# A change to a kernel

A Trainium2 kernel in raw Bass. Each change is traced through the code before it is run; then its result is given, and at the end why.

## The inputs

The reference program's inputs, by name, type and shape:

~~~text
x: float32 [64, 64, 128]
ctx_1024: float32 [64, 64, 128]
L0_attn_w_qkv: float32 [384, 128]
L0_attn_w_out: float32 [128, 128]
L0_xattn_q_w: float32 [128, 128]
L0_xattn_q_b: float32 [128]
L0_xattn_k_w: float32 [128, 128]
L0_xattn_k_b: float32 [128]
L0_xattn_v_w: float32 [128, 128]
L0_xattn_v_b: float32 [128]
L0_xattn_o_w: float32 [128, 128]
L0_xattn_o_b: float32 [128]
L0_ffn_router_w: float32 [128, 8]
L0_ffn_w1: float32 [8, 128, 128]
L0_ffn_w2: float32 [8, 128, 128]
L0_ffn_shared_gate_up: float32 [128, 256]
L0_ffn_shared_down: float32 [128, 128]
L0_ffn_shared_gate_w: float32 [128, 1]
~~~

## The kernel

This version passes the check below. Parts that the changes do not touch are left out, as marked.

~~~python
from contextlib import ExitStack
import numpy as np
import concourse.bass as bass
from concourse import mybir
ALU = mybir.AluOpType
ACT = mybir.ActivationFunctionType
F32 = mybir.dt.float32
F16 = mybir.dt.float16
BF16 = mybir.dt.bfloat16
AX_X = mybir.AxisListType.X
P = 128
D = 128
H, DH, S = 16, 8, 64
TOKENS = 64 * S
TILES = 4
G = TILES * P
NG = TOKENS // G
E = 8
PAIRS = H // 2
# ... lines 20 to 23 left out
W_SCALE = 256.0
# ... lines 25 to 27 left out
W_GATE, W_UP = W_1 + E, W_1 + E + 1
W_2 = W_UP + 1
W_DOWN = W_2 + E
W_OA = W_DOWN + 1
W_OB = W_OA + 4
NW = W_OB + 4
NW16 = W_UP + 1
# ... lines 35 to 43 stand in the diff
        def sb(name, shape, dt=F32):
            return ctx.enter_context(nc.sbuf_tensor(name, shape, dt))
        def sem(name):
            return ctx.enter_context(nc.semaphore(name))
        w = sb("w", [P, NW, D])
# ... lines 49 to 55 stand in the diff
        masks = sb("masks", [P, 4, S], BF16)
        den_ones = sb("den_ones", [P, 8, 32])
# ... lines 58 to 61 left out
        seg = sb("seg", [P, TILES, E])
        xt = sb("xt", [P, G])
        ct = sb("ct", [P, G])
        xn = sb("xn", [P, TILES, D])
        xt16, ct16 = sb("xt16", [P, 2, G], F16), sb("ct16", [P, 2, G], F16)
# ... lines 67 to 71 left out
        v_block = {a: sb("v_block" + a, [P, TILES, PAIRS, 32]) for a in "AB"}
# ... lines 73 to 85 left out
        mean_var = sb("mean_var", [P, TILES, 2])
        rstd = sb("rstd", [P, TILES])
        veps = sb("veps", [P, TILES])
        eps = sb("eps", [P, TILES])
        x1 = sb("x1", [P, TILES, D])
        x1b = sb("x1b", [P, TILES, D])
# ... lines 92 to 94 left out
        x3 = sb("x3", [P, TILES, D])
        logit = sb("logit", [P, TILES, E + 1])
        top = sb("top", [P, TILES, 8])
        small = [sb(f"small{k}", [P, TILES, E]) for k in range(6)]
        col = [sb(f"col{k}", [P, TILES]) for k in range(4)]
        gate = sb("gate", [P, TILES, E + 1])
        act_h = sb("act_h", [P, 2, G])
        sh_h = sb("sh_h", [P, G])
        moe_sum = sb("moe_sum", [P, TILES, D])
        bank = [ctx.enter_context(nc.psum_tensor(f"bank{i}", [P, 512], F32)) for i in range(BANKS)]
        scratch = {a: nc.dram_tensor("split_" + a, [4, P, G], F16).ap() for a in "AB"}
        score_bank, t_bank = bank[0:2], bank[2:4]
        ctx_bank, y_bank, den_bank, side_bank = bank[4], bank[5], bank[6], bank[7]
        expert_bank = bank[4:6]
        def per_attention(name):
# ... lines 110 to 119 stand in the diff
        xt_in, ct_in, xn_in, stored = sem("xt_in"), sem("ct_in"), sem("xn_in"), sem("stored")
        q_written, k_written = per_attention("q_written"), per_attention("k_written")
        v_written, v_placed = per_attention("v_written"), per_attention("v_placed")
# ... lines 123 to 125 left out
        roped_ready, rope_sum_ready = sem("roped_ready"), sem("rope_sum_ready")
# ... lines 127 to 131 left out
        ctx_written, ctx_kept = per_attention("ctx_written"), per_attention("ctx_kept")
# ... lines 133 to 138 left out
        res_ready, rstd_ready, normed = ({a: sem(name + a) for a in norms}
                                         for name in ("res_ready", "rstd_ready", "normed"))
        stats_ready, var_ready = ({a: sem(name + a) for a in norms} for name in ("stats_ready", "var_ready"))
        veps_ready = {a: sem("veps_ready" + a) for a in norms}
        biased = sem("biased")
        logits_written, logit_ready, exp_ready = sem("logits_written"), sem("logit_ready"), sem("exp_ready")
# ... lines 145 to 151 stand in the diff
            step(0, a=True, b=False, c=False, nxt=True)
            step(1, a=True, b=True, c=False, nxt=True)
            with eng.Fori(2, NG - 1) as n:
                step(n, a=True, b=True, c=True, nxt=True)
            step(NG - 1, a=True, b=True, c=True, nxt=False)
            step(NG, a=False, b=True, c=True, nxt=False)
            step(NG + 1, a=False, b=False, c=True, nxt=False)
        @block.sync
        def _(sp):
            sp.dma_start(xt[:], x_t[0]).then_inc(first_in, 16)
            sp.dma_start(w[:, 0:W_QB], weights[:, 0:W_QB]).then_inc(first_in, 16)
            sp.dma_start(ident[:], c_ident).then_inc(first_in, 16)
# ... lines 164 to 170 stand in the diff
                sp.dma_start(xn[:], x[0]).then_inc(xn_in, 16)
            def expert_loads():
                sp.dma_start(rw[:], router).then_inc(experts_in, 16)
                sp.dma_start(w[:, W_1:W_OA], weights[:, W_1:W_OA]).then_inc(experts_in, 16)
            def carry(n):
                if not isinstance(n, int):
                    sp.sem_inc(carried, 1)
            def stack_rows(a, part):
                base, order, rows, done = ((0, (0, 0, 1), q_rows, scores_stacked) if part == "q" else
                                           (2, (0, 1, 0), k_rows, t_stacked))
                for s, hl in enumerate(order):
                    src = scratch[a][base + hl].rearrange("(g r) t -> r g t", g=4)
                    sp.dma_start(rows[a][32 * s:32 * s + 32], src).then_inc(done[a], 16)
            def stack_blocks(a, part):
                base, order, blocks, done = ((0, (0, 0, 1), q_block, t_stacked) if part == "q" else
                                             (2, (0, 1, 0), k_block, scores_stacked))
                for s, hl in enumerate(order):
                    src = scratch[a][base + hl].rearrange("(g r) t -> r g t", g=4)
                    for r in range(4):
                        sp.dma_start(blocks[a][32 * s + 8 * r:32 * s + 8 * r + 8, :, r, :],
                                     src[8 * r:8 * r + 8]).then_inc(done[a], 16)
# ... lines 192 to 199 left out
            def step(n, a, b, c, nxt):
# ... lines 201 to 245 left out
                if nxt:
# ... lines 247 to 250 left out
                    carry(n)
                    sp.dma_start(ct[:], ctx_t[n + 1]).then_inc(ct_in, 16)
                if a:
                    sp.wait_ge(split_ready["B"], 2 * n + 2)
                    carry(n)
                    spill("B", "q")
                    sp.wait_ge(spilled["B"], 32 * n + 32)
# ... lines 258 to 263 stand in the diff
            spill("A", "k")
            sp.wait_ge(zeroed["A"], ZERO_FILLS)
# ... lines 266 to 268 left out
            other_loads()
            stack_rows("A", "k")
# ... lines 271 to 277 stand in the diff
            pool.memset(half_neg[:], -0.5).then_inc(pool_const, 1)
            pool.memset(eps[:], EPS).then_inc(pool_const, 1)
            pool.memset(seg[:], 1.0).then_inc(pool_const, 1)
            pool.wait_ge(pool_const, 3)
            pool.memset(seg[:, :, 0:1], 0.0).then_inc(pool_const, 1)
# ... lines 283 to 289 stand in the diff
                    .then_inc(rope_sum_ready, 1)
                pool.wait_ge(rope_sum_ready, 2 * n + k)
                pool.wait_ge(hi_ready["B"], 2 * n + k)
                pool.tensor_tensor(split[part + "B"][:, 1, :], rope_sum[:], split[part + "B"][:, 0, :],
                                   ALU.subtract).then_inc(split_ready["B"], 1)
            def inverse_root(n, j):
                pool.wait_ge(var_ready[j], 4 * n + 4)
# ... lines 297 to 305 stand in the diff
                if nxt:
                    pool.wait_ge(xt_hi, n + 2)
                    pool.tensor_tensor(xt16[:, 1, :], xt[:], xt16[:, 0, :], ALU.subtract).then_inc(xt_split, 1)
                if a:
                    pool.wait_ge(ct_hi, n + 1)
                    pool.tensor_tensor(ct16[:, 1, :], ct[:], ct16[:, 0, :], ALU.subtract).then_inc(ct_split, 1)
                if not b and not c:
                    pool.wait_ge(loaded, 16 * N_LOADS)
# ... lines 314 to 319 left out
                    pool.wait_ge(res_ready["B"], m + 1)
                if a:
# ... lines 322 to 333 stand in the diff
                pe.matmul(dst, weights16[:, 0, slot, :], moving16[:, 0, :], start=True, stop=False)
                pe.matmul(dst, weights16[:, 0, slot, :], moving16[:, 1, :], start=False, stop=False)
                return pe.matmul(dst, weights16[:, 1, slot, :], moving16[:, 0, :], start=False, stop=True)
            def project(slot, moving):
                return three_products(side_bank[:, :], w16, slot, moving)
            def project_rows(dst, source16, moving16):
                width = moving16[0].shape[-1]
                for t in range(TILES):
# ... lines 342 to 345 left out
                    mm = pe.matmul(out, source16[:, 1, tokens], moving16[0], start=False, stop=True)
# ... lines 347 to 349 left out
            def turn(dst, source):
                for t in range(TILES):
                    mm = pe.transpose(dst[:, t * P:(t + 1) * P], source(t), ident[:])
                return mm
            def half_scores(dst, t, half, a, rows, blocks, mask):
# ... lines 355 to 359 left out
                for gg in range(2):
                    g = 2 * half + gg
                    for b in range(2):
                        lo = t * P + 64 * b
                        mm = pe.matmul(dst[64 * b:64 * b + 64, gg * 256:gg * 256 + 256],
# ... lines 365 to 373 left out
            def turn_maxima(n, a):
                pe.wait_ge(max_ready[a], 8 * n + 8)
                for t in range(TILES):
                    mm = pe.transpose(side_bank[0:H, t * P:(t + 1) * P], neg_max[a][:, t, :], ident[:])
# ... lines 378 to 405 left out
            def spread_sums(n, a, u):
# ... lines 407 to 410 left out
                for k in range(4):
                    for part in (inv_hi, inv_lo):
                        mm = pe.matmul(y_bank[:, k * P:(k + 1) * P], spread[:, 4 * u + k, :], part[:],
                                       start=(part is inv_hi), stop=(part is inv_lo))
                mm.then_inc(spread_written[a], 1)
            def out_project(n, a, slot):
                pe.wait_ge(ctx_s_ready[a], 2 * n + 2)
                for t in range(TILES):
                    for i in range(2):
                        for b in range(2):
                            mm = pe.matmul(y_bank[64 * b:64 * b + 64, t * P:(t + 1) * P],
# ... lines 422 to 424 left out
            def expert(n, e):
                if e < E:
                    pe.wait_ge(silu_ready, (E + 1) * n + e + 1)
                    source = act_h[:, e % 2, :]
                else:
                    pe.wait_ge(sh_ready, n + 1)
                    source = sh_h[:]
                if e == 0:
                    pe.wait_ge(ctx_kept["B"], 2 * n + 2)
                elif e == 1:
                    pe.wait_ge(res_ready["B"], n + 1)
                elif e < 6:
                    pe.wait_ge(expert_added, (E + 1) * n + e - 1)
                elif e < 8:
                    pe.wait_ge(expert_added, (E + 1) * n + e)
                out_bank = expert_bank[e % 2 if e < 7 else e - 7]
                for t in range(TILES):
                    mm = pe.matmul(out_bank[:, t * P:(t + 1) * P], source[:, t * P:(t + 1) * P],
                                   w[:, W_2 + e, :], start=True, stop=True)
                mm.then_inc(expert_written, 1)
            def hidden(n, e):
                if e >= 2:
                    pe.wait_ge(silu_ready, (E + 1) * n + e - 1)
                three_products(t_bank[e % 2][:, :], w16, W_1 + e, x2t16).then_inc(h_written, 1)
            def up(n):
                pe.wait_ge(silu_ready, (E + 1) * n + E)
                three_products(t_bank[1][:, :], w16, W_UP, x2t16).then_inc(up_written, 1)
            def step(n, a, b, c, nxt):
                m, k = n - 1, n - 2
# ... lines 454 to 465 stand in the diff
                        pe.wait_ge(max_ready["A"], 8 * n + 8)
                    scores(m, "B", 0)
                if nxt:
# ... lines 469 to 477 stand in the diff
                    expert(k, 2)
                    hidden(k, 4)
                if nxt:
                    pe.wait_ge(split_ready["A"], 2 * n + 3)
                    project(W_KA, xt16).then_inc(k_written["A"], 1)
# ... lines 483 to 499 left out
                if a:
                    pe.wait_ge(t_stacked["A"], STACK * n + STACK)
                    if c:
                        pe.wait_ge(silu_ready, (E + 1) * k + 6)
# ... lines 504 to 521 left out
                if b:
                    if a:
                        pe.wait_ge(probs_ready["A"], 8 * n + 8)
                    elif c:
                        pe.wait_ge(expert_added, (E + 1) * k + 6)
# ... lines 527 to 532 left out
                if b:
                    t_scores(m, "B", 1)
                    if a:
                        pe.wait_ge(ctx_kept["A"], 2 * n + 2)
                        pe.wait_ge(inv_step["A"], 2 * n + 1)
                    context(m, "B", 0)
# ... lines 539 to 544 stand in the diff
                    context(m, "B", 1)
                if a:
# ... lines 547 to 554 left out
                if a:
                    pe.wait_ge(roped_ready, 4 * n + 2)
                    project_v(W_VB, ct16).then_inc(v_written["B"], 1)
                if c:
                    if b:
# ... lines 560 to 565 stand in the diff
                    spread_sums(m, "B", 0)
                if a:
# ... lines 568 to 576 stand in the diff
                    pe.wait_ge(v_placed["B"], 2 * n + 2)
# ... lines 578 to 584 stand in the diff
                        pe.wait_ge(max_ready["B"], 8 * m + 8)
                    else:
                        pe.wait_ge(max_ready["A"], 8 * n + 8)
                    scores(n + 1, "A", 0)
                if a:
                    pe.wait_ge(roped_ready, 4 * n + 3)
# ... lines 591 to 598 stand in the diff
                    expert(k, 7)
                if nxt:
                    scores(n + 1, "A", 2)
                if c:
                    if b:
                        pe.wait_ge(res_ready["B"], m + 1)
                    expert(k, 8)
                if nxt:
                    pe.wait_ge(roped_ready, 4 * n + 4)
                    project_v(W_VA, xt16).then_inc(v_written["A"], 1)
                if b:
                    pe.wait_ge(normed["B"], m + 1)
# ... lines 611 to 613 left out
                if b:
# ... lines 615 to 617 left out
                    project_rows(den_bank, x2t16, (rw16[:, 0, :], rw16[:, 1, :])).then_inc(logits_written, 1)
                if c:
                    pe.wait_ge(expert_added, (E + 1) * k + E + 1)
# ... lines 621 to 623 left out
            project(W_QA, xt16).then_inc(q_written["A"], 1)
            pe.wait_ge(split_ready["A"], 1)
            project(W_KA, xt16).then_inc(k_written["A"], 1)
            pe.wait_ge(split_ready["A"], 2)
            project_v(W_VA, xt16).then_inc(v_written["A"], 1)
            pe.wait_ge(v_placed["A"], 2)
            pe.wait_ge(zeroed["A"], ZERO_FILLS)
            pe.wait_ge(scores_stacked["A"], STACK)
            for t in range(TILES):
# ... lines 633 to 646 stand in the diff
                for half in range(2):
                    act.wait_ge(t_written[a], 8 * n + 2 * t + half + 1)
                    act.activation(probs[:, t % 2, half * 512:half * 512 + 512], t_bank[half][:, :],
                                   ACT.Exp, scale=SCALE).then_inc(probs_ready[a], 1)
            def keep_context(n, a, u):
                act.wait_ge(ctx_written[a], 2 * n + u + 1)
                act.copy(ctx_raw[a][:, 2 * u:2 * u + 2, :].rearrange("p t c -> p (t c)"), ctx_bank[:, :])\
                   .then_inc(ctx_kept[a], 1)
            def load_table(function):
                act.activation(warm[:], half_neg[:, 0:1], function).then_inc(warm_written, 1)
            def silu(n, e):
                act.wait_ge(h_written, (E + 1) * n + e + 1)
                if e >= 2:
                    act.wait_ge(expert_written, (E + 1) * n + e - 1)
                act.activation(act_h[:, e % 2, :], t_bank[e % 2][:, :], ACT.Silu,
                               scale=1 / W_SCALE).then_inc(silu_ready, 1)
            def step(n, a, b, c, nxt):
                m, k = n - 1, n - 2
                if nxt:
                    act.wait_ge(v_written["A"], n + 1)
                    if not isinstance(n, int):
                        act.sem_inc(carried_act, 1)
                    act.dma_start(xt[:], x_t[n + 1]).then_inc(xt_in, 16)
                if c:
                    silu(k, 0)
                if a:
                    act.wait_ge(max_turned["A"], n + 1)
                    maxima("A")
                if nxt:
                    act.wait_ge(xt_in, 16 * n + 16)
                    act.copy(xt16[:, 0, :], xt[:]).then_inc(xt_hi, 1)
                if c:
                    silu(k, 1)
                if nxt:
                    act.wait_ge(spilled["A"], 32 * n + 32)
                    act.wait_ge(q_written["A"], n + 2)
                    hi_part("q")
                if c:
                    silu(k, 2)
                    silu(k, 3)
                if a:
                    act.wait_ge(ct_in, 16 * n + 16)
                    if b:
                        act.wait_ge(v_written["B"], n)
                    act.copy(ct16[:, 0, :], ct[:]).then_inc(ct_hi, 1)
                if nxt:
                    act.wait_ge(k_written["A"], n + 2)
                    hi_part("k")
                if c:
                    silu(k, 4)
                    silu(k, 5)
# ... lines 698 to 702 left out
                    exps(n, "A", 0)
                    exps(n, "A", 1)
                    act.wait_ge(probs_used["A"], 4 * n + 1)
                    exps(n, "A", 2)
                    keep_context(n, "A", 0)
                    act.wait_ge(probs_used["A"], 4 * n + 2)
                    exps(n, "A", 3)
# ... lines 710 to 712 left out
                    exps(m, "B", 0)
# ... lines 714 to 718 left out
                    exps(m, "B", 1)
                if b:
                    act.wait_ge(probs_used["B"], 4 * m + 1)
                    exps(m, "B", 2)
                if a:
# ... lines 724 to 726 left out
                    act.copy(split["kB"][:, 0, :], rope_sum[:]).then_inc(hi_ready["B"], 1)
                if b:
                    keep_context(m, "B", 0)
                    act.wait_ge(probs_used["B"], 4 * m + 2)
                    exps(m, "B", 3)
                    if c:
                        load_table(ACT.Silu)
                    keep_context(m, "B", 1)
                if c:
                    silu(k, 6)
                    silu(k, 7)
# ... lines 738 to 755 stand in the diff
            act.wait_ge(first_in, 48)
            weight_hi(W_QA, W_QB)
            act.copy(xt16[:, 0, :], xt[:]).then_inc(xt_hi, 1)
            act.wait_ge(q_written["A"], 1)
# ... lines 760 to 765 stand in the diff
            weight_hi(W_1, NW16)
            act.activation(rw16[:, 0, :], rw[:], ACT.Copy, scale=W_SCALE).then_inc(w_hi_ready, 1)
            steps(step, act)
        @block.vector
        def _(dve):
            def lo_part(part):
                buf = split[part + "A"]
# ... lines 773 to 796 stand in the diff
                    dve.wait_ge(scores_written[a], 8 * n + 2 * t + half + 1)
                    dve.tensor_reduce(
                        neg_max[a][:, t, :].rearrange("p (r g) -> p g r", r=4)[:, 2 * half:2 * half + 2, :],
                        score_bank[half][:, :].rearrange("p (g r k) -> p g r k", g=2, k=S),
                        AX_X, ALU.max, negate=True).then_inc(max_ready[a], 1)
            def inverse_sums(n, a):
                dve.wait_ge(probs_used[a], 4 * n + 4)
                dve.reciprocal(inv_den[:], den_bank[:, 0:P]).then_inc(inv_step[a], 1)
                dve.wait_ge(inv_step[a], 2 * n + 1)
                dve.tensor_tensor(inv_own[:], inv_den[:], own_head[:], ALU.mult).then_inc(inv_step[a], 1)
# ... lines 807 to 809 left out
                dve.tensor_tensor(inv_lo[:], inv_own[:], inv_hi[:], ALU.subtract).then_inc(inv_ready[a], 1)
            def normalise(n, a, u):
                tiles = slice(2 * u, 2 * u + 2)
                dve.wait_ge(ctx_kept[a], 2 * n + u + 1)
                dve.wait_ge(spread_written[a], 2 * n + u + 1)
                dve.tensor_tensor(ctx_n[:, tiles].rearrange("p t i r q -> p (t i r q)"), y_bank[:, :],
                                  ctx_raw[a][:, tiles, :].rearrange("p t c -> p (t c)"),
                                  ALU.mult).then_inc(ctx_n_ready[a], 1)
                dve.wait_ge(ctx_n_ready[a], 2 * n + u + 1)
                dve.tensor_tensor(ctx_s[:, tiles], ctx_n[:, tiles, :, 0, :], ctx_n[:, tiles, :, 1, :],
                                  ALU.add).then_inc(ctx_s_ready[a], 1)
            def statistics(n, j, source):
                for t in range(TILES):
                    dve.bn_stats(stats[:, t, :], source[:, t, :]).then_inc(stats_ready[j], 1)
                dve.wait_ge(stats_ready[j], 4 * n + 4)
                if not isinstance(n, int):
                    dve.sem_inc(carried, 1)
                for t in range(TILES):
                    dve.bn_aggr(mean_var[:, t, :], stats[:, t, :]).then_inc(var_ready[j], 1)
            def normed_rows(n, j, source, dst):
                dve.wait_ge(rstd_ready[j], n + 1)
                for t in range(TILES):
                    ins = dve.tensor_scalar(dst[:, t, :], source[:, t, :], mean_var[:, t, 0:1],
                                            rstd[:, t:t + 1], ALU.subtract, ALU.mult)
                ins.then_inc(normed[j], 1)
            def add_residual(n, j, residual):
                dve.wait_ge(y_written[j], n + 1)
                dve.tensor_tensor(res[:].rearrange("p t d -> p (t d)"), y_bank[:, :],
                                  residual[:].rearrange("p t d -> p (t d)"), ALU.add)\
                   .then_inc(res_ready[j], 1)
                dve.wait_ge(res_ready[j], n + 1)
# ... lines 841 to 880 stand in the diff
                dve.wait_ge(up_written, n + 1)
                dve.scalar_tensor_tensor(out=sh_h[:], in0=t_bank[1][:, :], scalar=1 / W_SCALE,
                                         in1=act_h[:, E % 2, :], op0=ALU.mult, op1=ALU.mult)\
                   .then_inc(sh_ready, 1)
            def add_expert(n, e):
                if e > 0:
                    dve.wait_ge(expert_added, (E + 1) * n + e)
                dve.wait_ge(expert_written, (E + 1) * n + e + 1)
                before = x2 if e == 0 else moe_sum
                for t in range(TILES):
                    ins = dve.scalar_tensor_tensor(
                        out=moe_sum[:, t, :], in0=expert_bank[e % 2 if e < 7 else e - 7][:, t * P:(t + 1) * P],
                        scalar=gate[:, t, e:e + 1], in1=before[:, t, :], op0=ALU.mult, op1=ALU.add)
                ins.then_inc(expert_added, 1)
            def step(n, a, b, c, nxt):
# ... lines 896 to 933 left out
                if a:
                    normed_rows(n, "A", res, x1)
                if b:
# ... lines 937 to 957 stand in the diff
                    shared_hidden(k)
                if b:
                    dve.wait_ge(biased, m + 1)
                    add_residual(m, "B", x1b)
                if c:
                    add_expert(k, 7)
                if b:
                    normed_rows(m, "B", res, x2)
                if nxt:
# ... lines 967 to 986 stand in the diff
                                         in1=w16[:, 0, first:last, :], op0=ALU.mult, op1=ALU.subtract)\
                   .then_inc(w_split, 1)
            def turned_lo(n, a, source, dst):
                dve.wait_ge(x_hi[a], n + 1)
                dve.tensor_tensor(dst[:, 1, :], source[:, :], dst[:, 0, :], ALU.subtract)\
                   .then_inc(xt_ready[a], 1)
            def zero_fills(a):
                dve.memset(q_rows[a][96:128], 0.0).then_inc(zeroed[a], 1)
                dve.memset(k_rows[a][96:128], 1.0).then_inc(zeroed[a], 1)
                dve.memset(v_block[a][:], 0.0).then_inc(zeroed[a], 1)
            dve.memset(k_block["A"][:], 0.0).then_inc(zeroed["A"], 1)
# ... lines 998 to 1000 left out
            lo_part("q")
# ... lines 1002 to 1010 stand in the diff
            for t in range(TILES):
# ... lines 1012 to 1017 stand in the diff
            dve.wait_ge(w_hi_ready, 4)
            weight_lo(W_1, NW16)
            dve.scalar_tensor_tensor(out=rw16[:, 1, :], in0=rw[:], scalar=W_SCALE, in1=rw16[:, 0, :],
                                     op0=ALU.mult, op1=ALU.subtract).then_inc(w_split, 1)
            steps(step, dve)
def constants():
    half = DH // 2
    freq = 1.0 / 10000.0 ** (np.arange(half, dtype=np.float32) / half)
    angle = np.arange(S, dtype=np.float32)[None, :] * np.float32(freq)[:, None]
    cos, sin = np.cos(angle).astype(np.float32), np.sin(angle).astype(np.float32)
    rope = np.concatenate([np.tile(np.concatenate([cos, cos]), (H, 1)),
                           np.tile(np.concatenate([-sin, sin]), (H, 1))], axis=1)
    rope = rope / np.float32(W_SCALE)
    masks = np.zeros((P, 4, S), np.float32)
# ... lines 1032 to 1034 left out
    den_ones = np.zeros((P, TILES, 2, 2, TILES, 2, 2), np.float32)
# ... lines 1036 to 1046 left out
    return dict(rope=rope, c_ident=np.eye(P, dtype=np.float32),
                c_masks=masks.astype(mybir.dt.np(BF16)), c_den_ones=den_ones.reshape(P, 8, 32),
                c_spread=spread.reshape(P, 8, P), c_own_head=own_head.reshape(P, P))
def kernel(**inputs):
# ... lines 1051 to 1057 left out
    def out_slices(m):
# ... lines 1059 to 1062 left out
        return slots.reshape(4, P, D)
    q_w, k_w, v_w = a["L0_xattn_q_w"], a["L0_xattn_k_w"], a["L0_xattn_v_w"]
    gate_up = a["L0_ffn_shared_gate_up"]
    slots = [a["L0_attn_w_qkv"][i * D:(i + 1) * D].T for i in range(3)]
    slots += [q_w.T, swap_halves(q_w).T, k_w.T, swap_halves(k_w).T, v_w.T]
    slots += [*a["L0_ffn_w1"], gate_up[:, :D], gate_up[:, D:], *a["L0_ffn_w2"], a["L0_ffn_shared_down"]]
# ... lines 1069 to 1081 stand in the diff
           for k, v in arrays.items()}
    out = nc.dram_tensor("out", (NG, P, TILES, D), F32, kind="ExternalOutput").ap()
    decoder_layer(nc, out=out, **aps)
    result = run_bass_kernel_spmd(nc, [{"in_" + k: v for k, v in arrays.items()}], core_ids=[0])
    got = result.results[0]["out"]
    return np.ascontiguousarray(got.transpose(0, 2, 1, 3)).reshape(S, S, D)
~~~

## The check

Each version is built for the chip and then run in the instruction-level simulator with its race detector on. The run must end, and the outputs must be finite and agree with the reference within bounds. A version can fail by a data race, a semaphore race, a deadlock, NaN or inf, wrong values, a read of memory that it has not written, or a refusal by the build. The simulator fills memory that was never written with NaN and refuses most reads of bytes that still belong to an earlier tile.

## Change 1, to the kernel above

~~~diff
--- before.py
+++ after.py
@@ -35,9 +35,9 @@
 ROUTER = 16
 ROWS, BLOCKS = 16 * 3, 16 * 12
 STACK = ROWS + BLOCKS
-N_LOADS = 8
+N_LOADS = 9
 ZERO_FILLS = 5
-def decoder_layer(nc, x, x_t, ctx_t, weights, router, row_consts, biases, c_ident, c_masks,
+def decoder_layer(nc, x, x_t, ctx_t, weights, router, row_consts, v_biases, biases, c_ident, c_masks,
                   c_den_ones, c_spread, c_own_head, out):
     ctx = ExitStack()
     with ctx:
@@ -49,7 +49,9 @@
         w16 = sb("w16", [P, 2, NW16, D], F16)
         rw = sb("rw", [P, E + 1])
         rw16 = sb("rw16", [P, 2, E + 1], F16)
-        rows3 = sb("rows3", [P, 3, D])
+        rows3 = sb("rows3", [P, 2, D])
+        v_bias = sb("v_bias", [P, 2, P])
+        out_bias = sb("out_bias", [P, 1, D])
         bias = sb("bias", [P, 4])
         bias_s = sb("bias_s", [P, 4])
         ident = sb("ident", [P, P])
@@ -110,10 +112,11 @@
             return {a: sem(name + a) for a in "AB"}
         loaded, pool_const = sem("weights_loaded"), sem("pool_const")
         zeroed = per_attention("zeroed")
-        carried, carried_act = sem("waits_carried"), sem("waits_carried_act")
+        carried, carried_act, carried_pool = (sem("waits_carried" + e) for e in ("", "_act", "_pool"))
         warm_written = sem("warm_written")
         w_hi_ready, w_split = sem("w_hi_ready"), sem("w_split")
-        bias_scaled = sem("bias_scaled")
+        bias_scaled, v_bias_projected, out_bias_ready = (sem("bias_scaled"), sem("v_bias_projected"),
+                                                         sem("out_bias_ready"))
         xt_hi, xt_split, ct_hi, ct_split = sem("xt_hi"), sem("xt_split"), sem("ct_hi"), sem("ct_split")
         x_hi = per_attention("x_hi")
         first_in, experts_in = sem("first_in"), sem("experts_in")
@@ -145,7 +148,6 @@
         router_step, gates_ready = sem("router_step"), sem("gates_ready")
         h_written, silu_ready = sem("h_written"), sem("silu_ready")
         up_written, sh_ready = sem("up_written"), sem("sh_ready")
-        x3_free = sem("x3_free")
         expert_written, expert_added = sem("expert_written"), sem("expert_added")
         block = ctx.enter_context(nc.Block())
         def steps(step, eng):
@@ -164,7 +166,7 @@
             def other_loads():
                 sp.dma_start(w[:, W_QB:W_1], weights[:, W_QB:W_1]).then_inc(loaded, 16)
                 sp.dma_start(w[:, W_OA:NW], weights[:, W_OA:NW]).then_inc(loaded, 16)
-                for dst, src in ((rows3, row_consts), (bias, biases), (masks, c_masks), (den_ones, c_den_ones),
+                for dst, src in ((rows3, row_consts), (v_bias, v_biases), (bias, biases), (masks, c_masks), (den_ones, c_den_ones),
                                  (spread, c_spread), (own_head, c_own_head)):
                     sp.dma_start(dst[:], src).then_inc(loaded, 16)
                 sp.dma_start(ct[:], ctx_t[0]).then_inc(ct_in, 16)
@@ -258,6 +260,10 @@
                     carry(n)
                     stack_rows("B", "q")
                     stack_blocks("B", "q")
+                if c:
+                    sp.wait_ge(normed["C"], n - 1)
+                    carry(n)
+                    sp.dma_start(out[n - 2], x3[:]).then_inc(stored, 16)
             sp.wait_ge(split_ready["A"], 1)
             spill("A", "q")
             sp.wait_ge(split_ready["A"], 2)
@@ -271,7 +277,9 @@
             stack_blocks("A", "q")
             expert_loads()
             sp.wait_ge(zeroed["B"], ZERO_FILLS)
+            sp.sem_inc(stored, 16)
             steps(step, sp)
+            sp.wait_ge(stored, 16 * NG + 16)
         @block.gpsimd
         def _(pool):
             pool.memset(q_block["A"][:], 0.0).then_inc(zeroed["A"], 1)
@@ -283,7 +291,6 @@
             pool.wait_ge(xt_hi, 1)
             pool.tensor_tensor(xt16[:, 1, :], xt[:], xt16[:, 0, :], ALU.subtract).then_inc(xt_split, 1)
             pool.memset(q_block["B"][:], 0.0).then_inc(zeroed["B"], 1)
-            pool.sem_inc(x3_free, 1)
             def rope_sum_and_lo(n, part, k):
                 pool.wait_ge(roped_ready, 4 * n + 2 * k)
                 pool.tensor_tensor(rope_sum[:], roped[:, 0, :], roped[:, 1, :], ALU.add)\
@@ -297,9 +304,18 @@
                 pool.tensor_tensor(veps[:], mean_var[:, :, 1], eps[:], ALU.add).then_inc(veps_ready[j], 1)
                 pool.wait_ge(veps_ready[j], n + 1)
                 pool.tensor_tensor(rstd[:], veps[:], half_neg[:], ALU.pow).then_inc(rstd_ready[j], 1)
+            def normed_group(n):
+                pool.wait_ge(rstd_ready["C"], n + 1)
+                if not isinstance(n, int):
+                    pool.sem_inc(carried_pool, 1)
+                for t in range(TILES):
+                    ins = pool.tensor_scalar(x3[:, t, :], moe_sum[:, t, :], mean_var[:, t, 0:1],
+                                             rstd[:, t:t + 1], ALU.subtract, ALU.mult)
+                ins.then_inc(normed["C"], 1)
             def bias_residual(n):
+                pool.wait_ge(out_bias_ready, 1)
                 pool.wait_ge(normed["A"], n + 1)
-                pool.tensor_tensor(x1b[:], x1[:], rows3[:, 1:2, :].to_broadcast([P, TILES, D]), ALU.add)\
+                pool.tensor_tensor(x1b[:], x1[:], out_bias[:].to_broadcast([P, TILES, D]), ALU.add)\
                     .then_inc(biased, 1)
             def step(n, a, b, c, nxt):
                 m, k = n - 1, n - 2
@@ -322,12 +338,11 @@
                     bias_residual(n)
                 if c:
                     inverse_root(k, "C")
-                    pool.wait_ge(normed["C"], k + 1)
-                    pool.dma_start(out[k], x3[:]).then_inc(stored, 16)
                     pool.wait_ge(stored, 16 * k + 16)
-                    pool.sem_inc(x3_free, 1)
+                    if not isinstance(n, int):
+                        pool.sem_inc(carried_pool, 1)
+                    normed_group(k)
             steps(step, pool)
-            pool.wait_ge(stored, 16 * NG)
         @block.tensor
         def _(pe):
             def three_products(dst, weights16, slot, moving16):
@@ -454,12 +469,14 @@
                 if c:
                     hidden(k, 0)
                     hidden(k, 1)
+                if c:
+                    expert(k, 0)
+                    hidden(k, 2)
+                    expert(k, 1)
+                    hidden(k, 3)
                 if a and b:
                     pe.wait_ge(v_placed["A"], 2 * n + 2)
                     turn_maxima(n, "A")
-                if c:
-                    expert(k, 0)
-                    hidden(k, 2)
                 if b:
                     pe.wait_ge(scores_stacked["B"], STACK * m + STACK)
                     if a:
@@ -469,9 +486,6 @@
                     pe.wait_ge(xt_split, n + 2)
                     pe.wait_ge(max_t_ready["A"], n + 1)
                     project(W_QA, xt16).then_inc(q_written["A"], 1)
-                if c:
-                    expert(k, 1)
-                    hidden(k, 3)
                 if b:
                     scores(m, "B", 1)
                 if c:
@@ -539,6 +553,8 @@
                 if a:
                     if c:
                         pe.wait_ge(expert_added, (E + 1) * k + 6)
+                    if not b:
+                        pe.wait_ge(out_bias_ready, 1)
                     spread_sums(n, "A", 0)
                 if b:
                     t_scores(m, "B", 2)
@@ -560,6 +576,9 @@
                         pe.wait_ge(probs_ready["B"], 8 * m + 8)
                     hidden(k, 6)
                     hidden(k, 7)
+                    if b:
+                        pe.wait_ge(ctx_kept["B"], 2 * m + 2)
+                    expert(k, 6)
                 if b:
                     if a:
                         pe.wait_ge(res_ready["A"], n + 1)
@@ -568,9 +587,7 @@
                     pe.wait_ge(normed["A"], n + 1)
                     turn(den_bank, lambda t: x1[:, t, :]).then_inc(x_turned["A"], 1)
                 if c:
-                    if b:
-                        pe.wait_ge(ctx_kept["B"], 2 * m + 2)
-                    expert(k, 6)
+                    hidden(k, 8)
                 if b:
                     spread_sums(m, "B", 1)
                 if a:
@@ -578,7 +595,7 @@
                     pe.wait_ge(xt_ready["A"], n + 1)
                     project(W_QB, x1t16).then_inc(q_written["B"], 1)
                 if c:
-                    hidden(k, 8)
+                    up(k)
                 if nxt:
                     pe.wait_ge(scores_stacked["A"], STACK * n + 2 * STACK)
                     if b:
@@ -591,8 +608,6 @@
                     project(W_QBR, x1t16).then_inc(q_written["B"], 1)
                 if nxt:
                     scores(n + 1, "A", 1)
-                if c:
-                    up(k)
                 if b:
                     out_project(m, "B", W_OB)
                 if c:
@@ -633,14 +648,24 @@
                 scores(0, "A", t)
             turn_maxima(0, "A")
             pe.wait_ge(zeroed["B"], ZERO_FILLS)
+            pe.wait_ge(loaded, 16 * N_LOADS)
+            for i in range(2):
+                mm = pe.matmul(y_bank[:, 0:D], v_bias[:, i, :], w[:, W_OB + 2 * i, :],
+                               start=(i == 0), stop=(i == 1))
+            mm.then_inc(v_bias_projected, 1)
             pe.wait_ge(w_split, 2)
-            pe.wait_ge(loaded, 16 * N_LOADS)
             steps(step, pe)
         @block.scalar
         def _(act):
             def hi_part(part):
                 act.activation(split[part + "A"][:, 0, :], side_bank[:, :], ACT.Copy, scale=1 / W_SCALE)\
                    .then_inc(hi_ready["A"], 1)
+            def place_v(a):
+                for b in range(2):
+                    act.activation(v_block[a][64 * b:64 * b + 64, :, :, 16 * b:16 * b + 16],
+                                   side_bank[64 * b:64 * b + 64, :].rearrange("p (t c d) -> p t c d",
+                                                                              t=TILES, d=16),
+                                   ACT.Copy, scale=1 / W_SCALE).then_inc(v_placed[a], 1)
             def maxima(a):
                 act.copy(neg_max_t[a][:], side_bank[0:H, :]).then_inc(max_t_ready[a], 1)
             def exps(n, a, t):
@@ -738,18 +763,26 @@
                 if a:
                     act.wait_ge(x_turned["A"], n + 1)
                     act.copy(x1t16[:, 0, :], den_bank[:, :]).then_inc(x_hi["A"], 1)
+                    act.wait_ge(v_written["B"], n + 1)
+                    place_v("B")
                 if c:
                     silu(k, 8)
                 if a:
                     act.wait_ge(rope_sum_ready, 2 * n + 2)
                     act.copy(split["qB"][:, 0, :], rope_sum[:]).then_inc(hi_ready["B"], 1)
                 if b:
+                    load_table(ACT.Exp)
                     act.wait_ge(x_turned["B"], m + 1)
                     act.copy(x2t16[:, 0, :], t_bank[0][:, :]).then_inc(x_hi["B"], 1)
+                if nxt:
+                    act.wait_ge(v_written["A"], n + 2)
+                    place_v("A")
+                if b:
                     act.wait_ge(logit_ready, m + 1)
                     act.activation(small[0][:], small[1][:], ACT.Exp).then_inc(exp_ready, 1)
                     act.activation(col[0][:].unsqueeze(2), logit[:, :, E:E + 1], ACT.Exp, scale=-1.0)\
                        .then_inc(exp_ready, 1)
+                    load_table(ACT.Silu)
             def weight_hi(first, last):
                 act.activation(w16[:, 0, first:last, :], w[:, first:last, :], ACT.Copy, scale=W_SCALE)\
                    .then_inc(w_hi_ready, 1)
@@ -760,6 +793,9 @@
             hi_part("q")
             act.wait_ge(k_written["A"], 1)
             hi_part("k")
+            act.wait_ge(zeroed["A"], ZERO_FILLS)
+            act.wait_ge(v_written["A"], 1)
+            place_v("A")
             act.wait_ge(loaded, 16 * N_LOADS)
             weight_hi(W_QB, W_1)
             act.wait_ge(experts_in, 32)
@@ -773,24 +809,12 @@
                 dve.scalar_tensor_tensor(out=buf[:, 1, :], in0=side_bank[:, :], scalar=1 / W_SCALE,
                                          in1=buf[:, 0, :], op0=ALU.mult, op1=ALU.subtract)\
                    .then_inc(split_ready["A"], 1)
-            def place_v(a):
-                for b in range(2):
-                    dst = v_block[a][64 * b:64 * b + 64, :, :, 16 * b:16 * b + 16]
-                    src = side_bank[64 * b:64 * b + 64, :].rearrange("p (t c d) -> p t c d", t=TILES, d=16)
-                    if a == "A":
-                        dve.tensor_scalar(dst, src, 1 / W_SCALE, None, ALU.mult).then_inc(v_placed[a], 1)
-                    else:
-                        bv = rows3[64 * b:64 * b + 64, 0, :].rearrange("p (c d) -> p c d", d=16)
-                        for t in range(TILES):
-                            ins = dve.scalar_tensor_tensor(out=dst[:, t], in0=src[:, t], scalar=1 / W_SCALE,
-                                                           in1=bv, op0=ALU.mult, op1=ALU.add)
-                        ins.then_inc(v_placed[a], 1)
             def rotate(s, col_b):
                 dve.scalar_tensor_tensor(
                     out=roped[:, s, :].rearrange("p (b s) -> p b s", s=S),
                     in0=side_bank[:, :].rearrange("p (b s) -> p b s", s=S),
                     scalar=bias_s[:, col_b:col_b + 1],
-                    in1=rows3[:, 2:3, S * s:S * s + S].to_broadcast([P, G // S, S]),
+                    in1=rows3[:, 1:2, S * s:S * s + S].to_broadcast([P, G // S, S]),
                     op0=ALU.add, op1=ALU.mult).then_inc(roped_ready, 1)
             def maxima(n, a, t):
                 for half in range(2):
@@ -841,40 +865,43 @@
                 statistics(n, j, res)
             def bc(a):
                 return a.to_broadcast([P, TILES, E])
-            def router_gates(n):
-                done = [0]
-                def chain(ins):
-                    done[0] += 1
-                    ins.then_inc(router_step, 1)
-                    dve.wait_ge(router_step, ROUTER * n + done[0])
+            done = [0]
+            def chain(n, ins):
+                done[0] += 1
+                ins.then_inc(router_step, 1)
+                dve.wait_ge(router_step, ROUTER * n + done[0])
+            def router_logits(n):
+                done[0] = 0
                 dve.wait_ge(logits_written, n + 1)
-                chain(dve.tensor_scalar(logit[:].rearrange("p t e -> p (t e)"),
-                                        den_bank[:, 0:TILES * (E + 1)], 1 / W_SCALE, None, ALU.mult))
+                chain(n, dve.tensor_scalar(logit[:].rearrange("p t e -> p (t e)"),
+                                           den_bank[:, 0:TILES * (E + 1)], 1 / W_SCALE, None, ALU.mult))
                 if not isinstance(n, int):
                     dve.sem_inc(carried, 1)
                 for t in range(TILES):
                     last = dve.max(top[:, t, :], logit[:, t, 0:E])
-                chain(last)
+                chain(n, last)
+                lg, first = logit[:, :, 0:E], top[:, :, 0:1]
+                dve.tensor_tensor(small[1][:], lg, bc(first), ALU.subtract).then_inc(logit_ready, 1)
+            def router_gates(n):
                 lg, first, second = logit[:, :, 0:E], top[:, :, 0:1], top[:, :, 1:2]
-                dve.tensor_tensor(small[1][:], lg, bc(first), ALU.subtract).then_inc(logit_ready, 1)
-                chain(dve.tensor_tensor(small[2][:], lg, bc(second), ALU.is_gt))
-                chain(dve.tensor_tensor(small[3][:], lg, bc(second), ALU.is_equal))
-                chain(dve.tensor_tensor_scan(small[4][:].rearrange("p t e -> p (t e)"),
-                                             seg[:].rearrange("p t e -> p (t e)"),
-                                             small[3][:].rearrange("p t e -> p (t e)"), 0.0,
-                                             ALU.mult, ALU.add))
-                chain(dve.tensor_tensor(col[1][:].unsqueeze(2), first, second, ALU.is_gt))
-                chain(dve.tensor_scalar(col[1][:], col[1][:], -1.0, 2.0, ALU.mult, ALU.add))
-                chain(dve.tensor_tensor(small[4][:], small[4][:], bc(col[1][:].unsqueeze(2)), ALU.is_le))
-                chain(dve.tensor_tensor(small[4][:], small[4][:], small[3][:], ALU.mult))
-                chain(dve.tensor_tensor(small[4][:], small[4][:], small[2][:], ALU.add))
+                chain(n, dve.tensor_tensor(small[2][:], lg, bc(second), ALU.is_gt))
+                chain(n, dve.tensor_tensor(small[3][:], lg, bc(second), ALU.is_equal))
+                chain(n, dve.tensor_tensor_scan(small[4][:].rearrange("p t e -> p (t e)"),
+                                                seg[:].rearrange("p t e -> p (t e)"),
+                                                small[3][:].rearrange("p t e -> p (t e)"), 0.0,
+                                                ALU.mult, ALU.add))
+                chain(n, dve.tensor_tensor(col[1][:].unsqueeze(2), first, second, ALU.is_gt))
+                chain(n, dve.tensor_scalar(col[1][:], col[1][:], -1.0, 2.0, ALU.mult, ALU.add))
+                chain(n, dve.tensor_tensor(small[4][:], small[4][:], bc(col[1][:].unsqueeze(2)), ALU.is_le))
+                chain(n, dve.tensor_tensor(small[4][:], small[4][:], small[3][:], ALU.mult))
+                chain(n, dve.tensor_tensor(small[4][:], small[4][:], small[2][:], ALU.add))
                 dve.wait_ge(exp_ready, 2 * n + 2)
-                chain(dve.tensor_reduce(col[2][:], small[0][:], AX_X, ALU.add))
-                chain(dve.reciprocal(col[2][:], col[2][:]))
-                chain(dve.tensor_tensor(small[4][:], small[4][:], small[0][:], ALU.mult))
-                chain(dve.tensor_tensor(gate[:, :, 0:E], small[4][:], bc(col[2][:].unsqueeze(2)), ALU.mult))
-                chain(dve.tensor_scalar(col[3][:], col[0][:], 1.0, None, ALU.add))
-                chain(dve.reciprocal(gate[:, :, E:E + 1], col[3][:].unsqueeze(2)))
+                chain(n, dve.tensor_reduce(col[2][:], small[0][:], AX_X, ALU.add))
+                chain(n, dve.reciprocal(col[2][:], col[2][:]))
+                chain(n, dve.tensor_tensor(small[4][:], small[4][:], small[0][:], ALU.mult))
+                chain(n, dve.tensor_tensor(gate[:, :, 0:E], small[4][:], bc(col[2][:].unsqueeze(2)), ALU.mult))
+                chain(n, dve.tensor_scalar(col[3][:], col[0][:], 1.0, None, ALU.add))
+                chain(n, dve.reciprocal(gate[:, :, E:E + 1], col[3][:].unsqueeze(2)))
                 assert done[0] == ROUTER
             def shared_hidden(n):
                 dve.wait_ge(silu_ready, (E + 1) * n + E + 1)
@@ -937,21 +964,19 @@
                     normalise(m, "B", 0)
                 if a:
                     turned_lo(n, "A", den_bank, x1t16)
-                    dve.wait_ge(v_written["B"], n + 1)
-                    place_v("B")
                 if b:
                     normalise(m, "B", 1)
                 if a:
                     dve.wait_ge(rope_sum_ready, 2 * n + 1)
                     dve.wait_ge(q_written["B"], 2 * n + 1)
                     rotate(0, 0)
-                if c:
-                    add_expert(k, 6)
                 if nxt:
                     maxima(n + 1, "A", 0)
                 if a:
                     dve.wait_ge(q_written["B"], 2 * n + 2)
                     rotate(1, 1)
+                if c:
+                    add_expert(k, 6)
                 if nxt:
                     maxima(n + 1, "A", 1)
                 if c:
@@ -967,20 +992,17 @@
                     maxima(n + 1, "A", 2)
                 if b:
                     turned_lo(m, "B", t_bank[0], x2t16)
+                    router_logits(m)
                 if c:
                     add_expert(k, 8)
-                if nxt:
-                    dve.wait_ge(v_written["A"], n + 2)
-                    place_v("A")
+                if c:
+                    dve.wait_ge(expert_added, (E + 1) * k + E + 1)
+                    statistics(k, "C", moe_sum)
+                if b:
+                    router_gates(m)
+                if nxt:
                     maxima(n + 1, "A", 3)
-                if b:
-                    router_gates(m)
-                if c:
-                    dve.wait_ge(expert_added, (E + 1) * k + E + 1)
-                    dve.wait_ge(x3_free, k + 1)
-                    statistics(k, "C", moe_sum)
-                if c:
-                    normed_rows(k, "C", moe_sum, x3)
+                if c:
                     dve.wait_ge(normed["C"], k + 1)
             def weight_lo(first, last):
                 dve.scalar_tensor_tensor(out=w16[:, 1, first:last, :], in0=w[:, first:last, :], scalar=W_SCALE,
@@ -1002,9 +1024,6 @@
             dve.wait_ge(hi_ready["A"], 2)
             lo_part("k")
             zero_fills("A")
-            dve.wait_ge(zeroed["A"], ZERO_FILLS)
-            dve.wait_ge(v_written["A"], 1)
-            place_v("A")
             dve.memset(k_block["B"][:], 0.0).then_inc(zeroed["B"], 1)
             zero_fills("B")
             dve.wait_ge(pool_const, 4)
@@ -1012,6 +1031,9 @@
                 maxima(0, "A", t)
             dve.wait_ge(loaded, 16 * N_LOADS)
             dve.tensor_scalar(bias_s[:], bias[:], W_SCALE, None, ALU.mult).then_inc(bias_scaled, 1)
+            dve.wait_ge(v_bias_projected, 1)
+            dve.tensor_tensor(out_bias[:, 0, :], y_bank[:, 0:D], rows3[:, 0, :], ALU.add)\
+               .then_inc(out_bias_ready, 1)
             dve.wait_ge(bias_scaled, 1)
             dve.wait_ge(w_hi_ready, 2)
             weight_lo(W_QB, W_1)
@@ -1069,13 +1091,14 @@
     slots += [*out_slices(a["L0_attn_w_out"]), *out_slices(a["L0_xattn_o_w"])]
     consts = constants()
     q_b, k_b = a["L0_xattn_q_b"].reshape(D, 1), a["L0_xattn_k_b"].reshape(D, 1)
-    row_consts = np.stack([np.broadcast_to(a["L0_xattn_v_b"], (P, D)), np.broadcast_to(a["L0_xattn_o_b"], (P, D)),
-                           consts.pop("rope")], axis=1)
+    row_consts = np.stack([np.broadcast_to(a["L0_xattn_o_b"], (P, D)), consts.pop("rope")], axis=1)
+    v_b = np.zeros((4, 2, 2, DH, 2, P), np.float32)
+    v_b[:, 0] = a["L0_xattn_v_b"].reshape(2, 4, 2, DH).transpose(1, 2, 3, 0)[..., None]
     arrays = dict(
         x=np.ascontiguousarray(x.transpose(0, 2, 1, 3)), x_t=group_t(a["x"]), ctx_t=group_t(a["ctx_1024"]),
         weights=np.ascontiguousarray(np.stack(slots, axis=1)),
         router=np.concatenate([a["L0_ffn_router_w"], a["L0_ffn_shared_gate_w"]], axis=1),
-        row_consts=row_consts,
+        row_consts=row_consts, v_biases=v_b.reshape(P, 2, P),
         biases=np.concatenate([q_b, swap_halves(q_b), k_b, swap_halves(k_b)], axis=1), **consts)
     nc = bacc.Bacc("TRN2", target_bir_lowering=False, num_devices=1)
     aps = {k: nc.dram_tensor("in_" + k, v.shape, mybir.dt.from_np(v.dtype), kind="ExternalInput").ap()
~~~

### Trace

1. The hunks in diff order.
- Constants: `N_LOADS` goes from 8 to 9, and a `v_biases` argument is added.
- Buffers: `rows3` shrinks to 2 rows; `v_bias` [128,2,128] and `out_bias` [128,1,128] are new.
- Semaphores: `carried_pool`, `v_bias_projected` and `out_bias_ready` are added, `x3_free` is removed.
- SP: loads `v_bias`, stores `x3` to `out[n - 2]`, adds 16 to `stored` before the steps, waits for it at the end.
- Pool: `normed_group` writes `x3`; `bias_residual` reads `out_bias`; the out DMA leaves.
- PE: experts 0 and 1 with hidden 2 and 3 move ahead of `turn_maxima(n, "A")`; `expert(k, 6)`, `hidden(k, 8)` and `up(k)` move earlier; a bias matmul uses `y_bank`; a wait guards `spread_sums(n, "A", 0)`.
- ACT: takes over `place_v`; two table loads are added.
- DVE: loses `place_v`, splits the router into two functions, moves `add_expert(k, 6)` and the C statistics, adds `out_bias`.
- Host: builds `v_biases` of shape (128,2,128) and a 2-row `row_consts`.

2. Does the load count agree? Two `w` slices plus seven pairs (`rows3, v_bias, bias, masks, den_ones, spread, own_head`) make 9, so `16 * N_LOADS` = 144 is reached. The rope row is now index 1, and `rotate` reads `rows3[:, 1:2, ...]`. The output bias is index 0, read in the `out_bias` add. These indices agree.

3. Is `y_bank` safe in the setup? PE waits `loaded` 144, writes `y_bank[:, 0:D]` with slots `W_OB` and `W_OB + 2`, and increments `v_bias_projected`. DVE waits 1, reads one PSUM input and one SBUF input, and increments `out_bias_ready`. The next `y_bank` writer printed is `spread_sums(0, "A", 0)`, which in step 0 (b false) waits `out_bias_ready` 1. DVE gets there after `maxima(0, "A", t)`, whose increments PE's setup `turn_maxima` needs, so no cycle lies here. Whether the head layout of `v_b` agrees with `out_slices` rests on omitted lines.

4. Does ACT's `place_v` meet zeroed memory? For A in the setup, `act.wait_ge(zeroed["A"], ZERO_FILLS)` precedes it, and all five fills count. For B, ACT waits `v_written["B"]`, and PE had waited `zeroed["B"]` before its steps, so the fills come first. PE's wait `v_placed["B"]` 2n+2 still stands before `project(W_QB, ...)` overwrites `side_bank`. For step 0 the count is two increments, threshold 2. The source is PSUM and the destination fp32 SBUF, which ScalarE may use.

5. Could `normed_group` race on `x3`, `moe_sum`, `mean_var` or `rstd`? Pool waits `stored` 16k+16: at k = 0 the SP `sem_inc` of 16 meets it, at k = 1 the value 32 needs the store of `out[0]`. DVE ends the step on `dve.wait_ge(normed["C"], k + 1)`, so its next writes of `moe_sum` and `mean_var` follow Pool's reads. SP waits `normed["C"]` n-1 = k+1 before reading `x3`. These accesses are ordered.

6. Can `expert(k, 6)` at its earlier place be reached? It waits `ctx_kept["B"]` 2m+2, `silu_ready` 9k+7 and `expert_added` 9k+6. `spread_sums(n, "A", 0)` already waited for the last of these. ACT runs `keep_context(m, "B", 1)` and then `silu(k, 6)`, whose `h_written` 9k+7 comes from the `hidden(k, 6)` just before. `hidden(k, 8)` waits `silu_ready` 9k+7, and `up(k)` waits 9k+8, given by `silu(k, 7)`. DVE's `add_expert(k, 6)` after `rotate(1, 1)` precedes the need of `expert(k, 7)`. Nothing circular shows here.

7. What does the first PE reorder wait for? The new PE order in a step with a, b and c is `hidden(k, 0)`, `hidden(k, 1)`, `expert(k, 0)`, `hidden(k, 2)`, `expert(k, 1)`, `hidden(k, 3)`, then `turn_maxima(n, "A")`. The function `expert` begins with `pe.wait_ge(silu_ready, (E + 1) * n + e + 1)`. Steps 0 and 1 have c false, so the first trip that matters is n = 2, k = 0.
- `expert(0, 0)` needs `silu_ready` 1.
- `hidden(0, 2)` needs 0+2-1 = 1.
- `expert(0, 1)` needs 2, and `hidden(0, 3)` also needs 2.

8. When does ACT give the second increment? Its step is printed and not altered here: `silu(k, 0)`, then `if a: act.wait_ge(max_turned["A"], n + 1)` with `maxima("A")`, then the `xt16` copy, then `silu(k, 1)`. At n = 2 ACT gives `silu_ready` 1 and then waits for `max_turned["A"]` 3. Could that already be 3? The setup's `turn_maxima(0, "A")` serves group 0 and the call in step 1 serves group 1. Group 2 is served only by `turn_maxima(2, "A")`, which itself waits `max_ready["A"]` 24. Its increment line is omitted, but ACT's `maxima` copies `side_bank[0:H, :]`, which that function's transposes write.

9. The two streams therefore close a cycle. PE at `expert(0, 1)` waits for `silu_ready` 2; the increment is `silu(0, 1)`, which stands behind ACT's `max_turned["A"]` 3; that stands behind PE's `turn_maxima(2, "A")`, which comes after `expert(0, 1)` on PE. Could PE skip ahead? The Trainium skill's TensorE page says that only weight loads are pulled ahead while matmuls keep program order, and it describes no passing of a semaphore wait. ACT's queue is strict FIFO, so `silu(0, 1)` cannot overtake either. In the former order `turn_maxima` came before both experts, and `expert(k, 1)` followed the wait on `max_t_ready["A"]`.

10. Could another engine free it? `silu_ready` is incremented in `silu` on ACT alone among the printed lines, and a PE turn is the needed event for ACT. DVE, Pool and SP then stop on their own waits for PE or ACT.

11. Remaining places, briefly. Two pointer scalars in Pool's `tensor_scalar` are both fp32 SBUF columns. `router_logits(m)` ahead of `add_expert(k, 8)` depends on PE work issued after `expert(k, 8)`, and that expert does not need the later add. The statistics of C follow `expert_added` 9k+9. None of these is met before the stop at n = 2.

12. Weighing. The setup and steps 0 and 1 show no earlier fault in the printed lines. The PE and ACT cycle in the first trip with a, b and c holds on every schedule, as it follows from program order on two engines and two monotone semaphores. The forecast is a deadlock at n = 2, between PE's `expert(0, 1)` and ACT's `act.wait_ge(max_turned["A"], n + 1)`.

Verdict before the run: it deadlocks (chance of passing: 3 in 100).

### Result

The version deadlocked.

~~~text
DeadlockException: Deadlock detected!
simulate(): machine quiescent with 8 timeline(s) still parked — deadlock:
  Core 0: ACT waits for PE, PE waits for ACT.
  The program has branches, so an instruction said to be still to come may never run.
  Core 0: ACT is stuck at I-3329 (TensorCopy, kernel.py:670): max_turnedA (Sem149) is 2 and must be >= 3. PE I-1566 (Matmult, kernel.py:392) would add 1, but comes 13 instructions after I-1543, where PE is stuck; 1 more instruction would add to it.
  Core 0: PE is stuck at I-1543 (RegisterAlu, just before kernel.py:457): silu_ready (Sem206) is 1 and must be >= 2. ACT I-3327 (Activation, kernel.py:686) adds 1 on each pass of its loop, and ACT is stuck in that loop at I-3329; 35 more instructions would add to it.
  Core 0: SP is stuck at I-288 (EventSemaphore, just before kernel.py:200): max_t_readyA (Sem151) is 2 and must be >= 3. ACT I-3329 (TensorCopy, kernel.py:670) would add 1, but ACT is stuck at it; 1 more instruction would add to it.
  Core 0: PL is stuck at I-570 (TensorTensor, kernel.py:324): xt_hi (Sem113) is 3 and must be >= 4. ACT I-3335 (TensorCopy, kernel.py:702) would add 1, but comes 2 instructions after I-3329, where ACT is stuck.
  Core 0: DVE is stuck at I-3998 (TensorScalarPtr, kernel.py:809): hi_readyA (Sem133) is 6 and must be >= 7. ACT I-3348 (Activation, kernel.py:661) would add 1, but comes 7 instructions after I-3329, where ACT is stuck; 1 more instruction wo
~~~

## Trying a fix

Steps 7 to 9 found it: ACT's Sem149 is 2 and needs 3, PE's Sem206 is 1 and needs 2. A repair must let `silu(k, 1)` run before ACT's `max_turned["A"]` wait; it needs only `hidden(k, 1)`, and PE's new order stays.

~~~diff
--- before.py
+++ after.py
@@ -695,4 +695,5 @@
                 if c:
                     silu(k, 0)
+                    silu(k, 1)
                 if a:
                     act.wait_ge(max_turned["A"], n + 1)
@@ -701,6 +702,4 @@
                     act.wait_ge(xt_in, 16 * n + 16)
                     act.copy(xt16[:, 0, :], xt[:]).then_inc(xt_hi, 1)
-                if c:
-                    silu(k, 1)
                 if nxt:
                     act.wait_ge(spilled["A"], 32 * n + 32)
~~~

PE issues `hidden(k, 1)` before `expert(k, 0)`, so `silu(k, 1)` gives `silu_ready` 9k+2 and PE reaches `turn_maxima`. The `h_written` wait also follows the old reads of `act_h[:, 1, :]` by `expert(k - 1, 7)`. Counts stay the same. The remaining risk is a second fault hidden behind the first, in the moved router, `place_v`, store or statistics; the printed lines show none, yet many lines are left out. Chance of passing: 80 in 100.

The patched version passed the check.

The pass confirms that letting `silu(k, 1)` run before the `max_turned["A"]` wait cures the deadlock; the patched version was not run on a chip. PE keeps the order that the change gave it. The patch gives up one placement on ACT: `maxima("A")` and the `xt16` copy now stand behind `silu(k, 1)`. The other hunks passed together and are not proven one by one.

## Why change 1 failed

Each engine meets its semaphore waits in its own program order; the rule comes from the code and the message. Before the change, `turn_maxima(n, "A")` stood ahead of `expert(k, 1)` on PE, so ACT could pass its wait and reach `silu(k, 1)`. The Trainium skill's TensorE page lets only weight loads be pulled ahead and calls ACT strict FIFO, so a chip would likely hang too (not run).

The trace in hindsight. The forecast was right. Steps 7 to 9 decided it, and they hold. The message confirms the counts of `silu_ready` and `max_turned["A"]` in step 8 and the claim of step 10 that SP, Pool and DVE stop behind the pair. Step 8 inferred the increment of `max_turned["A"]` from an omitted line; the message places it on PE, after the blocked wait. Step 3 left the bias layout open because `out_slices` is partly omitted. The patched version keeps that layout and its outputs agree, which settles the doubt for this check. Its pass also supports the orders of steps 4, 5, 6 and 11 in the simulator.

To carry over. When work that waits on another engine is moved ahead of the instruction that this other engine waits for, write both engines' orders side by side for each kind of trip in which both pieces run, here first at n = 2, and check that each wait's increment precedes the other engine's blocked point.
